# A change to a kernel

A Trainium2 kernel in raw Bass. Each change is traced through the code before it is run; then its result is given, and at the end why.

## The inputs

From the reference program:

~~~python
kernel_name = 'mk_flamingo_gated_d1_seqx_r4_e7b2b3'
~~~

The reference program's inputs, by name, type and shape:

~~~text
x: float32 [16, 256, 256]
ctx_1024: float32 [16, 256, 256]
g_xattn: float32 [1]
g_ffn: float32 [1]
L0_xattn_W_Q: float32 [16, 256, 16]
L0_xattn_W_K: float32 [16, 256, 16]
L0_xattn_W_V: float32 [16, 256, 16]
L0_xattn_g_w: float32 [256, 256]
L0_xattn_g_b: float32 [256]
L0_xattn_out_w: float32 [256, 256]
L0_xattn_out_b: float32 [256]
L0_ffn_Wg: float32 [256, 8]
L0_ffn_Wu: float32 [8, 256, 512]
L0_ffn_Wd: float32 [8, 512, 256]
L0_ffn_W1: float32 [256, 512]
L0_ffn_W2: float32 [512, 256]
~~~

## The kernel

This version passes the check below. Parts that the changes do not touch are left out, as marked.

~~~python
from contextlib import ExitStack
import numpy as np
import concourse.bass as bass
from concourse import mybir
F32, F16 = mybir.dt.float32, mybir.dt.float16
I32, U32 = mybir.dt.int32, mybir.dt.uint32
ALU, ACT, AX = mybir.AluOpType, mybir.ActivationFunctionType, mybir.AxisListType
P = 128
B, L, D, H = 16, 256, 256, 16
HD = D // H
T = B * L // P
KC = D // P
E, F = 8, 512
FC = F // P
CPB = L // P
WS = 256.0
QS = 16.0
LN_EPS = 1e-5
GN_EPS = 1e-5 * (QS * QS) ** 2
CAP = T * P + P
NJ = 2 * T + E
NU = (E + 1) * 4
UP, DOWN = 0, 2 * (E + 1)
UNROLL = 4
class Idx:
    def __init__(self, c, i=None):
        self.c, self.i = c, i
    def at(self, n, k=0):
        v = n * self.c + k
        return v if self.i is None else self.i * (UNROLL * n) + v
    def per(self, m, n, k=0):
        v = n * (self.c // m) + k
        return v if self.i is None else self.i * (UNROLL // m * n) + v
    def slot(self, n):
        return self.c % n
    def __add__(self, k):
        return Idx(self.c + k, self.i)
def tables():
# ... lines 39 to 42 left out
    scale = base[None, :] ** power[:, None]
# ... lines 44 to 65 left out
    before = (np.arange(P)[:, None] < np.arange(P)[None, :])
    e8 = np.arange(E)
    c32 = [cos.reshape(P, -1), sin.reshape(P, -1), smask.reshape(P, -1), tri, np.eye(P),
           np.tile(e8, (P, 1)), np.tile(e8 * CAP, (P, 1)), np.arange(P)[:, None],
# ... lines 70 to 75 left out
NQKVG = 4 * D
WA = dict(qkvg=KC * NQKVG, out=KC * D, gate=KC * E)
def cuts(widths):
    at, out = 0, {}
    for name, n in widths.items():
        out[name] = slice(at, at + n)
        at += n
    return out, at
def build(nc, x_d, ctx_d, wa_d, bias_d, gains_d, wf_d, c32_d, c16_d, out_d):
# ... lines 85 to 90 left out
    by_expert = nc.dram_tensor("rows_by_expert", [E * CAP, D], F32).ap()
    answers = nc.dram_tensor("answers", [NJ * P, D], F32).ap()
    with ExitStack() as ctx:
        def sb(name, shape, dt=F32, c=ctx):
            return c.enter_context(nc.sbuf_tensor(name, shape, dt))
        def ps(name, shape, dt=F32, c=ctx):
            return c.enter_context(nc.psum_tensor(name, shape, dt))
        def sem(name):
            return ctx.enter_context(nc.semaphore(name))
        def wait(eng, s, value):
            if not isinstance(value, int) or value > 0:
                eng.wait_ge(s, value)
        X = sb("X", [P, T, D])
        XT = sb("XT", [P, T, 2, KC, P], F16)
        WFH = sb("WFH", [P, NU, F], F16)
        WFL = sb("WFL", [P, NU, F], F16)
# ... lines 107 to 109 left out
        IDX = sb("IDX", [P, T, 2])
        POS = sb("POS", [P, T, 2])
        GAP = sb("GAP", [P, T])
        seen = sb("seen", [P, 2, E], F16)
        shift = CPB * 4 * D
        def const(name):
            c = cut32[name]
            return c32[:, c.start - shift:c.stop - shift]
        def const16(name):
            return c16[:, cut16[name]]
        with ExitStack() as c1:
            s1 = lambda name, shape, dt=F32: sb(name, shape, dt, c1)
            rot = s1("rot", [P, 2, CPB, 2 * D])
            WAH = s1("WAH", [P, na], F16)
            WAL = s1("WAL", [P, na], F16)
# ... lines 125 to 129 left out
            QKC = s1("QKC", [P, na - KC * NQKVG])
            swp = s1("swp", [P, 2 * D])
            q4 = s1("q4", [P, 2, H, 4, HD], F16)
            QT = s1("QT", [P, H // 2, P], F16)
            KT = s1("KT", [P, H // 2, P], F16)
            sim = s1("sim", [P, H, P])
            V = s1("V", [P, 2, H // 2, 4, HD])
            rT = s1("rT", [P, KC, P])
            sq = s1("sq", [P, D])
            G = s1("G", [P, 2, D])
# ... lines 140 to 142 left out
            VS = s1("VS", [P, 2, D], F16)
# ... lines 144 to 146 left out
            NPW = H + 2
# ... lines 148 to 167 left out
            bVG = ps("bVG", [P, 2 * D], F32, c1)
            bQT = ps("bQT", [P, H // 2, P], F16, c1)
            bS = [ps(f"bS{a}", [P, 4, P], F32, c1) for a in range(2)]
            bR = ps("bR", [P, 2 * D], F32, c1)
            bY = ps("bY", [P, 2 * D], F32, c1)
# ... lines 173 to 187 left out
            rstd = sem("rstd")
            nm1, nm2 = sem("nm1"), sem("nm2")
            xn_done, xn2_done = sem("xn_done"), sem("xn2_done")
# ... lines 191 to 195 left out
            hi4, lo4, dup4 = sem("hi4"), sem("lo4"), sem("dup4")
# ... lines 197 to 202 left out
            pv = sem("pv")
            sq_done, rg_done, y_done = sem("sq_done"), sem("rg_done"), sem("y_done")
            ss_done = sem("ss_done")
            yt, x2t = sem("yt"), sem("x2t")
# ... lines 207 to 212 left out
            rk_done, pos_f = sem("rk_done"), sem("pos_f")
            scat = [sem(f"scat{k}") for k in range(4)]
            w_scaled, w_hi, w_lo = sem("w_scaled"), sem("w_hi"), sem("w_lo")
            FIRST, LAST = -4, 37
            LOOP = (8, 28)
            LN1, XN, PROJ, ROT, SCORE, PV, YY, YT, OUT, XN2, X2T, ROUTE, SCAT = (
                4, 3, 2, 1, 0, -1, -2, -3, -4, -4, -5, -6, -6)
            def steps(eng, step):
                def straight(s):
                    step(lambda k: Idx(s + k) if 0 <= s + k < T else None, s)
                for s in range(FIRST, LOOP[0]):
                    straight(s)
                with eng.Fori(0, (LOOP[1] - LOOP[0]) // UNROLL) as i:
                    for u in range(UNROLL):
                        step(lambda k, u=u: Idx(LOOP[0] + u + k, i), None)
                for s in range(LOOP[1], LAST + 1):
                    straight(s)
            def so_far(stages, tile_of, s):
                if s is not None:
                    return sum(min(max(s + k + 1, 0), T) for k in stages)
                z = [tile_of(k) for k in stages]
                return z[0].i * (UNROLL * len(z)) + sum(k.c + 1 for k in z)
            def heads_of(a):
                return a.rearrange("p (g a e) -> p g a e", a=2, e=HD)
            def unit_of(tile_of, s):
                if s is None:
                    return tile_of(LN1)
                return Idx(s - FIRST) if 0 <= s - FIRST < NU else None
            def stat_step(tile_of, s):
                if s is None:
                    return tile_of(LN1)
                return Idx(s - FIRST) if s - FIRST < T + 8 else None
# ... lines 245 to 272 left out
            def _(pool):
                nc.gpsimd.memset(pexp[:, :], -0.5).then_inc(prep_p, 1)
                nc.gpsimd.memset(pin[:, :, :], 1.0).then_inc(prep_p, 1)
                nc.gpsimd.memset(V[:, :, :, :, :], 0.0).then_inc(prep_p, 1)
                pool.wait_ge(prep_p, 2)
                def step(tile_of, s):
                    t = tile_of(ROT)
                    if t is not None:
                        pool.wait_ge(rots, t.at(1, 1))
                        nc.gpsimd.tensor_tensor(QKC[:, 0:2 * D], QKC[:, 0:2 * D], swp[:, :], ALU.add
                                                ).then_inc(rotated, 1)
                    n = stat_step(tile_of, s)
                    if n is not None and (n.i is not None or n.c >= 1):
                        m = n + -1
                        pool.wait_ge(var_ready, m.at(1, 1))
                        for k, used in ((XN, xn_done), (XN2, xn2_done)):
                            if tile_of(k - 2) is not None:
                                pool.wait_ge(used, tile_of(k - 2).at(1, 1))
                        nc.gpsimd.tensor_tensor(pout[:, m.slot(2), :], pin[:, m.slot(2), :], pexp[:, :],
                                                ALU.pow).then_inc(rstd, 1)
                    c = tile_of(SCAT)
                    if c is not None:
                        pool.wait_ge(pos_done, c.at(1, 1))
                        pool.wait_ge(xn2_done, c.at(1, 1))
                    t = tile_of(YY)
                    if t is not None:
                        pool.wait_ge(rg_done, t.at(1, 1))
                        pool.wait_ge(rstd, n.at(1))
                        nc.gpsimd.tensor_tensor(
                            y[:, t.slot(2), :].rearrange("p (h e) -> p h e", h=H),
                            y[:, t.slot(2), :].rearrange("p (h e) -> p h e", h=H),
                            pout[:, (n + -1).slot(2), 0:H].unsqueeze(2).to_broadcast([P, H, HD]),
                            ALU.mult).then_inc(y_done, 1)
                    t = c
                    if t is not None:
                        for k in range(2):
                            pool.indirect_dma_start(
                                by_expert[:, :], bass.IndirectOffsetOnAxis(ap=posi[:, t.slot(4), k:k + 1], axis=0),
                                xn2[:, t.slot(4), :], None).then_inc(scat[t.slot(4)], 16)
                    t = tile_of(ROT)
                    if t is not None and t.c % 2 == 0:
                        pool.wait_ge(vs_hi, t.per(2, 1, 1))
                        nc.gpsimd.tensor_tensor(heads_of(VS[:, 1, :]), V[:, t.slot(2), :, 0::3, :], heads_of(VS[:, 0, :]), ALU.subtract
                                                ).then_inc(vs_done, 1)
                    u = unit_of(tile_of, s)
                    if u is not None:
                        pool.wait_ge(w_hi, u.at(1, 1))
                        nc.gpsimd.tensor_tensor(WFL[:, bass.ds(u.at(1), 1), :].rearrange("p o n -> p (o n)"),
                                                stage[:, u.slot(2), :],
                                                WFH[:, bass.ds(u.at(1), 1), :].rearrange("p o n -> p (o n)"),
                                                ALU.subtract).then_inc(w_lo, 1)
                steps(pool, step)
                for k in range(4):
                    pool.wait_ge(scat[k], 2 * 16 * (T // 4))
            @block.scalar
            def _(act):
# ... lines 329 to 335 left out
                def step(tile_of, s):
# ... lines 337 to 352 left out
                    if w is not None:
# ... lines 354 to 358 left out
                        for a, at in ((0, q4[:, 0, :, 0::2, :]), (1, q4[:, 1, :, 0:2, :])):
                            nc.scalar.activation(at, r[:, a].unsqueeze(2).to_broadcast([P, H, 2, HD]),
                                                 ACT.Copy).then_inc(hi4, 1)
                    t = tile_of(PV)
                    if t is not None:
                        act.wait_ge(pvt, t.at(1, 1))
                        wait(act, pv, t.at(1))
                        nc.scalar.activation(rT[:, :, :], bRT, ACT.Copy).then_inc(rt_out, 1)
                    if w is not None:
                        act.wait_ge(proj_vg, w.at(1, 1))
                        wait(act, pvt, w.at(1, -1))
                        nc.scalar.activation(V[:, w.slot(2), :, 0::3, :], heads_of(bVG[:, 0:D]), ACT.Copy,
                                             scale=1.0 / WS).then_inc(v_done, 1)
                        if w.c % 2 == 0:
                            act.wait_ge(v_done, w.at(1, 1))
                            wait(act, stated, w.per(2, 1))
                            nc.scalar.activation(heads_of(VS[:, 0, :]), V[:, w.slot(2), :, 0::3, :], ACT.Copy
                                                 ).then_inc(vs_hi, 1)
                    r, t = tile_of(X2T), tile_of(YT)
                    if r is not None:
                        act.wait_ge(x2t, r.at(1, 1))
                    if t is not None:
                        act.wait_ge(yt, t.at(1, 1))
                        wait(act, outp, t.at(1))
                        nc.scalar.activation(ys[:, 0], bY[:, 0:D].rearrange("p (k n) -> p k n", k=KC),
                                             ACT.Copy).then_inc(y_hi, 1)
                    if r is not None:
                        nc.scalar.activation(XT[:, bass.ds(r.at(1), 1), 0].rearrange("p o k n -> p (o k n)"),
                                             bY[:, D:2 * D], ACT.Copy).then_inc(x2_hi, 1)
                    t = tile_of(PV)
                    if t is not None:
                        act.wait_ge(pv, t.at(1, 1))
                        wait(act, ss_done, t.at(1))
                        nc.scalar.activation(sq[:, :], ret, ACT.Square).then_inc(sq_done, 1)
                    if w is not None:
                        wait(act, rg_done, w.at(1, -1))
                        nc.scalar.activation(G[:, w.slot(2), :], bVG[:, D:2 * D], ACT.Silu, scale=1.0 / WS
                                             ).then_inc(g_done, 1)
                    t = tile_of(XN2)
                    if t is not None:
                        act.wait_ge(nm2, t.at(1, 1))
                        wait(act, scat[t.slot(4)], t.per(4, 32))
                        nc.scalar.activation(xn2[:, t.slot(4), :], X[:, bass.ds(t.at(1), 1), :].rearrange("p o d -> p (o d)"),
                                             ACT.Identity, bias=nm[:, 1, t.slot(2):t.slot(2) + 1],
                                             scale=pout[:, (n + -1).slot(2), H:H + 1]).then_inc(xn2_done, 1)
                    t = tile_of(XN)
                    if t is not None:
                        act.wait_ge(nm1, t.at(1, 1))
                        wait(act, t1, t.at(1, -1))
                        nc.scalar.activation(xn[:, t.slot(2), :], X[:, bass.ds(t.at(1), 1), :].rearrange("p o d -> p (o d)"),
                                             ACT.Identity, bias=nm[:, 0, t.slot(2):t.slot(2) + 1],
                                             scale=pout[:, (n + -1).slot(2), H + 1:H + 2]).then_inc(xn_done, 1)
                    u = unit_of(tile_of, s)
                    if u is not None:
# ... lines 413 to 421 left out
            def _(dve):
# ... lines 423 to 425 left out
                for k in range(KC):
                    vec.tensor_reduce(vmean[:, k, :], wv[:, k, 2], AX.X, ALU.add).then_inc(prep_v, 1)
                dve.wait_ge(prep_v, 2)
                for k in range(KC):
# ... lines 430 to 460 left out
                def row(a, t):
                    return a[:, bass.ds(t.at(1), 1), :].rearrange("p o d -> p (o d)")
                def group(a, t):
                    return a[:, bass.ds(t.at(1, -3), 4), :]
                def mask_round(t, r):
                    dve.wait_ge(scored, t.at(2, r + 1))
                    wait(dve, pvt if r else pvh, t.at(1))
                    for a in range(2):
                        vec.tensor_tensor(sim[:, 8 * r + a:8 * r + 8:2, :], bS[a][:, :, :],
                                          const("tri").unsqueeze(1).to_broadcast([P, 4, P]), ALU.mult
                                          ).then_inc(masked, 1)
                def step(tile_of, s):
# ... lines 473 to 498 left out
                    if r is not None:
                        dve.wait_ge(top8, r.at(1, 1))
                        vec.tensor_tensor(gap1[:, r.slot(4):r.slot(4) + 1], m8[:, 1:2], m8[:, 0:1], ALU.subtract
                                          ).then_inc(gap_done, 1)
                        vec.max_index(i8[:, :], m8[:, :], bY[:, D:D + E]).then_inc(top_ix, 1)
                    if m is not None and t is not None:
                        vec.bn_stats(st6[:, 1, :], row(X, t)).then_inc(stats_in, 1)
# ... lines 506 to 508 left out
                    if m is not None and p is not None:
                        dve.wait_ge(ss_done, p.at(1, 1))
                        z = vec.tensor_scalar(pin[:, m.slot(2), 0:H], pin[:, m.slot(2), 0:H], 1.0 / HD, GN_EPS,
                                              ALU.mult, ALU.add)
# ... lines 513 to 524 left out
                    if r is not None:
                        dve.wait_ge(one_done, r.at(1, 1))
                        vec.scalar_tensor_tensor(out=hot[:, :], in0=const("e8"), scalar=ix[:, r.slot(4), 1:2],
                                                 in1=one1[:, :], op0=ALU.is_equal, op1=ALU.add).then_inc(hot_done, 1)
                    if m is not None:
                        if t is not None or q is not None:
                            for k, w_ in ((1, t), (0, q)):
                                if w_ is not None:
                                    vec.bn_aggr(mv[:, k, w_.slot(2), :], st6[:, k, :]).then_inc(aggr, 1)
                            dve.wait_ge(aggr, so_far((LN1 - 1, OUT), tile_of, s))
                            for k, w_ in ((1, t), (0, q)):
                                if w_ is not None:
                                    z = vec.tensor_scalar(pin[:, m.slot(2), H + 1 - k:H + 2 - k],
                                                          mv[:, k, w_.slot(2), 1:2], LN_EPS, None, ALU.add)
                        z.then_inc(var_ready, 1)
                    c = tile_of(SCORE)
                    if c is not None and c.c % 2 == 0:
                        dve.wait_ge(stated, c.per(2, 1, 1))
                        dve.wait_ge(rotated, w.at(1, 1) if w is not None else T)
                        vec.tensor_tensor(Sm, bSt, const("smask"), ALU.mult).then_inc(sm_done, 1)
                        dve.wait_ge(sm_done, c.per(2, 1, 1))
                        wait(dve, qs_done, c.per(2, 1))
                        vec.tensor_copy(S4[:, 0, :], Sm).then_inc(s4_hi, 1)
                        dve.wait_ge(s4_hi, c.per(2, 1, 1))
                        vec.tensor_tensor(S4[:, 1, :], Sm, S4[:, 0, :], ALU.subtract).then_inc(s4_done, 1)
                    if w is not None:
                        dve.wait_ge(hi4, w.at(2, 2))
                        rr = QKC[:, 0:2 * D].rearrange("p (a h e) -> p a h e", a=2, h=H)
                        for a, slot in ((0, 1), (1, 2)):
                            vec.tensor_tensor(q4[:, a, :, slot, :], rr[:, a], q4[:, a, :, 0, :], ALU.subtract
                                              ).then_inc(lo4, 1)
                        for a, slot in ((0, 1), (1, 2)):
                            dve.wait_ge(lo4, w.at(2, a + 1))
                            vec.tensor_copy(q4[:, a, :, 3, :], q4[:, a, :, slot, :]).then_inc(dup4, 1)
                    if c is not None:
                        mask_round(c, 0)
                    if r is not None:
                        dve.wait_ge(ranked, r.at(1, 1))
                        vec.tensor_tensor(rk[:, :], bY[:, D + E:D + 2 * E], const("ebase"), ALU.add
                                          ).then_inc(rk_done, 1)
                        wait(dve, seen_done, r.at(1))
                        vec.tensor_tensor(seen[:, (r + 1).slot(2), :], seen[:, r.slot(2), :], hot[:, :], ALU.add
                                          ).then_inc(seen_done, 1)
                    t = tile_of(PV)
                    if t is not None:
                        dve.wait_ge(pv, t.at(1, 1))
                        dve.wait_ge(sq_done, t.at(1, 1))
                        dve.wait_ge(g_done, t.at(1, 1))
                        wait(dve, yt, t.at(1, -1))
                        vec.tensor_tensor(y[:, t.slot(2), :], ret, G[:, t.slot(2), :], ALU.mult
                                          ).then_inc(rg_done, 1)
                        vec.tensor_reduce(pin[:, n.slot(2), 0:H], sq[:, :].rearrange("p (h e) -> p h e", h=H),
                                          AX.X, ALU.add).then_inc(ss_done, 1)
                    if r is not None:
                        dve.wait_ge(rk_done, r.at(1, 1))
                        for k in range(2):
                            vec.scalar_tensor_tensor(out=junk[:, k, :], in0=const("e8"),
                                                     scalar=ix[:, r.slot(4), k:k + 1], in1=rk[:, :],
                                                     op0=ALU.is_equal, op1=ALU.mult,
                                                     accum_out=pos2[:, r.slot(4), k:k + 1]).then_inc(pos_f, 1)
                    t = tile_of(YT)
                    if t is not None:
                        dve.wait_ge(y_hi, t.at(1, 1))
                        if tile_of(X2T) is not None:
                            dve.wait_ge(x2_hi, tile_of(X2T).at(1, 1))
                        vec.tensor_tensor(ys[:, 1], bY[:, 0:D].rearrange("p (k n) -> p k n", k=KC), ys[:, 0],
                                          ALU.subtract).then_inc(y_lo, 1)
                    t = tile_of(X2T)
                    if t is not None:
# ... lines 594 to 598 left out
                    if r is not None:
                        dve.wait_ge(pos_f, r.at(2, 2))
                        wait(dve, scat[r.slot(4)], r.per(4, 32))
                        vec.tensor_copy(posi[:, r.slot(4), :], pos2[:, r.slot(4), :]).then_inc(pos_done, 1)
                        if r.c % 4 == 3:
                            vec.tensor_copy(group(POS, r), pos2[:, :, :])
                    for k, (off, done, used) in enumerate(((XN, nm1, xn_done), (XN2, nm2, xn2_done))):
                        t = tile_of(off)
                        if t is not None:
                            dve.wait_ge(rstd, n.at(1))
                            wait(dve, used, t.at(1, -1))
                            vec.scalar_tensor_tensor(
                                out=nm[:, k, t.slot(2):t.slot(2) + 1], in0=mv[:, k, t.slot(2), 0:1], scalar=-1.0,
                                in1=pout[:, (n + -1).slot(2), H + 1 - k:H + 2 - k],
                                op0=ALU.mult, op1=ALU.mult).then_inc(done, 1)
                    if c is not None:
                        mask_round(c, 1)
                    t = tile_of(PROJ)
                    if t is not None:
                        dve.wait_ge(proj_qk, t.at(1, 1))
                        wait(dve, hi4, t.at(2))
                        k = t.c % 2
                        vec.tensor_tensor(QKC[:, 0:2 * D], bQK[:, :], rot[:, 0, k, :], ALU.mult
# ... lines 622 to 631 left out
            def _(pe):
                mm = nc.tensor.matmul
                def three(out, parts, first=True, last=True):
                    ops = [(sh, mh) for sh, sl, mh, ml in parts] + \
                          [(sh, ml) for sh, sl, mh, ml in parts] + [(sl, mh) for sh, sl, mh, ml in parts]
                    for k, (st, mo) in enumerate(ops):
                        z = mm(out, st, mo, start=first and k == 0, stop=last and k == len(ops) - 1)
                    return z
                def wa(name, k, a=0, b=None):
                    n = (cuta[name].stop - cuta[name].start) // KC
                    lo = cuta[name].start + k * n
                    b = n if b is None else b
                    return WAH[:, lo + a:lo + b], WAL[:, lo + a:lo + b]
                pe.wait_ge(prep_v, 4)
                pe.wait_ge(dve_chain, 12)
                pe.wait_ge(prep_p, 3)
                def slots_transposed(a, done):
                    src = q4[:, a].rearrange("p (g b) j e -> p g (b j e)", b=2)
                    for g in range(H // 2):
                        z = nc.tensor.transpose(bQT[:, g, :], src[:, g, :], const16("ident"))
                    z.then_inc(done, 1)
                def score_round(t, r):
                    wait(pe, masked, t.at(4, 2 * r))
                    for g in range(4):
                        for a in range(2):
                            q = slice(64 * a, 64 * a + 64)
                            z = mm(bS[a][:, g, :], KT[q, 4 * r + g, :], QT[q, 4 * r + g, :],
                                   start=True, stop=True)
                    z.then_inc(scored, 1)
                def step(tile_of, s):
# ... lines 662 to 667 left out
                            nc.tensor.transpose(bT[:, k, :], xn[:, t.slot(2), P * k:P * k + P], const("ident"))
# ... lines 669 to 684 left out
                    if w is not None:
                        pe.wait_ge(dup4, w.at(2, 2))
                        wait(pe, kt_out, w.at(1))
                        wait(pe, sm_done, (w + 1).per(2, 1))
                        slots_transposed(0, qt)
                    t = tile_of(OUT)
                    if t is not None:
                        pe.wait_ge(y_lo, t.at(1, 1))
                        if tile_of(ROUTE) is not None:
                            pe.wait_ge(x2_lo, tile_of(ROUTE).at(1, 1))
                        three(bY[:, 0:D], [(ys[:, 0, k], ys[:, 1, k], *wa("out", k)) for k in range(KC)], last=False)
                        mm(bY[:, 0:D], const16("ones"), biasw[:, D:2 * D], start=False, stop=True).then_inc(outp, 1)
                    t = tile_of(ROUTE)
                    if t is not None:
# ... lines 699 to 721 left out
                                           VS[:, a, 32 * g:32 * g + 32], start=a == 0, stop=a == 1)
                            z.then_inc(stated, 1)
                        score_round(w, 0)
                    if p is not None:
                        for c in range(KC):
                            pe.wait_ge(masked, p.at(4, 2 + 2 * c))
                            for a in range(2):
                                for k in range(4):
                                    g = 4 * c + k
                                    z = mm(bRT[32 * k:32 * k + 32, c, :],
                                           V[:, p.slot(2), g, 2 * a:2 * a + 2, :].rearrange("p a e -> p (a e)"),
                                           sim[:, 2 * g + a, :], start=p.c % 2 == 0 and c == 0 and a == 0,
                                           stop=c == 1 and a == 1)
                            z.then_inc(pvt if c else pvh, 1)
                    t = tile_of(ROUTE)
                    if t is not None:
                        pe.wait_ge(hot_done, t.at(1, 1))
                        wait(pe, seen_done, t.at(1))
                        mm(bY[:, D + E:D + 2 * E], const16("before"), hot[:, :], start=True, stop=False)
                        mm(bY[:, D + E:D + 2 * E], const16("ones"), seen[:, t.slot(2), :], start=False, stop=True
                           ).then_inc(ranked, 1)
                    t, r = tile_of(YT), tile_of(X2T)
                    if t is not None or r is not None:
                        a = tile_of(OUT)
                        if a is not None:
                            pe.wait_ge(x2_done, a.at(1, 1))
                        a = tile_of(ROUTE)
                        if a is not None:
                            pe.wait_ge(rk_done, a.at(1, 1))
                    if t is not None:
                        pe.wait_ge(y_done, t.at(1, 1))
                        for k in range(KC):
                            z = nc.tensor.transpose(bY[:, P * k:P * k + P], y[:, t.slot(2), P * k:P * k + P],
                                                    const("ident"))
                        z.then_inc(yt, 1)
                    if r is not None:
                        pe.wait_ge(xn2_done, r.at(1, 1))
                        for k in range(KC):
                            z = nc.tensor.transpose(bY[:, D + P * k:D + P * k + P], xn2[:, r.slot(4), P * k:P * k + P],
                                                    const("ident"))
                        z.then_inc(x2t, 1)
                    if p is not None:
                        pe.wait_ge(rt_out, p.at(1, 1))
                        for c in range(KC):
                            z = nc.tensor.transpose(ret[:, P * c:P * c + P], rT[:, c, :], const("ident"))
                        z.then_inc(pv, 1)
                    if w is not None:
                        score_round(w, 1)
                    t = tile_of(PROJ)
                    if t is not None:
                        wait(pe, g_done, t.at(1))
                        three(bVG[:, 0:D], [(xcs[:, 0, KC + k], xcs[:, 1, KC + k], *wa("qkvg", k, 2 * D, 3 * D))
                                            for k in range(KC)])
# ... lines 775 to 779 left out
        NS = 4
        E0, E1 = NS, NS + NJ
        NP = T + NJ
        with ExitStack() as c2:
# ... lines 784 to 823 left out
            LOAD, XTR, UPS, HTR, DNS = 4, 2, 1, 0, -1
            CF = E1 + 1
            STEPS = (-4, CF + T)
            LOOPS = ((8, 72), (E1 + 4, E1 + 24))
            def steps2(eng, step, between=lambda: None):
                def kind(p):
                    return "routed" if E0 <= p < E1 else "shared"
                def straight(s):
                    step(lambda k: (Idx(s + k), kind(s + k)) if 0 <= s + k < NP else (None, None),
                         Idx(s - CF) if 0 <= s - CF < T else None)
# ... lines 834 to 846 left out
            def routed(p):
                return p + -E0
            def shared(p, first):
                return p if first else p + -NJ
            def token_tile(p):
                return shared(p, p.i is None and p.c < E0)
# ... lines 853 to 888 left out
                def place(m):
                    wait(pool, mixed, m.at(1, -3))
                    wait(pool, posg_done, m.at(1))
                    nc.gpsimd.tensor_copy(posg[:, m.slot(4), :],
                                          posk[:, bass.ds(m.at(1), 1), :].rearrange("p o d -> p (o d)")
                                          ).then_inc(posg_done, 1)
                def gather(m):
                    for a in range(2):
                        pool.indirect_dma_start(Y12[:, m.slot(4), a, :], None, answers[:, :],
                                                bass.IndirectOffsetOnAxis(ap=posg[:, m.slot(4), a:a + 1], axis=0)
                                                ).then_inc(y12[m.slot(4)], 16)
# ... lines 900 to 941 left out
                def link(op):
                    n[0] += 1
                    op.then_inc(ch, 1)
                    dve.wait_ge(ch, n[0])
                part = const("part")
                dve.wait_ge(counted, 1)
                vec.scalar_tensor_tensor(out=zrow[:, :], in0=cnt[:, :], scalar=part, in1=const("ebase"),
                                         op0=ALU.add, op1=ALU.add).then_inc(zrows_known, 1)
# ... lines 950 to 956 left out
                link(vec.scalar_tensor_tensor(out=delta[:, :], in0=cs[:, :], scalar=float(P), in1=const("ebase"),
                                              op0=ALU.mult, op1=ALU.subtract))
# ... lines 959 to 986 left out
                def row(a, t):
                    return a[:, bass.ds(t.at(1), 1), :].rearrange("p o d -> p (o d)")
# ... lines 989 to 1021 left out
                def turn():
                    pe.wait_ge(tiles_known, 1)
                    row = xg_t[0:1, :, :].rearrange("p k n -> p (k n)")
                    for k in range(2):
                        z = mm(row[:, k * NJ:k * NJ + NJ], tj[0:NJ, 3 + k:4 + k], const("ident")[0:NJ, 0:NJ],
                               start=True, stop=True)
                    z.then_inc(turned, 1)
                turn()
                def expert(p, kind):
                    if kind == "shared":
                        return 2 * E
                    j = routed(p)
                    e = pe.value_load(ints[0:1, bass.ds(j.at(1, NJ), 1)], min_val=0, max_val=E - 1)
                    return e * 2
                def unit(a, u):
                    return a[:, bass.ds(u, 1), :].rearrange("p o n -> p (o n)")
# ... lines 1038 to 1046 left out
                            z = nc.tensor.transpose(xg_t[:, k, :], xg[:, j.slot(4), P * k:P * k + P], const("ident"))
# ... lines 1048 to 1093 left out
def kernel(x, ctx_1024, g_xattn, g_ffn, L0_xattn_W_Q, L0_xattn_W_K, L0_xattn_W_V, L0_xattn_g_w, L0_xattn_g_b,
# ... lines 1095 to 1097 left out
    def heads(w):
        return np.asarray(w).transpose(1, 0, 2).reshape(D, D)
    def rows(w):
        w = np.asarray(w)
        return w.reshape(KC, P, w.shape[1]).transpose(1, 0, 2).reshape(P, -1)
# ... lines 1103 to 1115 left out
    args = [nc.dram_tensor(n, a.shape, mybir.dt.from_np(a.dtype), kind="ExternalInput").ap()
            for n, a in arrays.items()]
    out = nc.dram_tensor("out", (B, L, D), F32, kind="ExternalOutput").ap()
# ... lines 1119 to 1122 left out
~~~

## The check

Each version is built for the chip and then run in the instruction-level simulator with its race detector on. The run must end, and the outputs must be finite and agree with the reference within bounds. A version can fail by a data race, a semaphore race, a deadlock, NaN or inf, wrong values, a read of memory that it has not written, or a refusal by the build. The simulator fills memory that was never written with NaN and refuses most reads of bytes that still belong to an earlier tile.

## Change 1, to the kernel above

~~~diff
--- before.py
+++ after.py
@@ -290,10 +290,6 @@
                                 pool.wait_ge(used, tile_of(k - 2).at(1, 1))
                         nc.gpsimd.tensor_tensor(pout[:, m.slot(2), :], pin[:, m.slot(2), :], pexp[:, :],
                                                 ALU.pow).then_inc(rstd, 1)
-                    c = tile_of(SCAT)
-                    if c is not None:
-                        pool.wait_ge(pos_done, c.at(1, 1))
-                        pool.wait_ge(xn2_done, c.at(1, 1))
                     t = tile_of(YY)
                     if t is not None:
                         pool.wait_ge(rg_done, t.at(1, 1))
@@ -303,24 +299,32 @@
                             y[:, t.slot(2), :].rearrange("p (h e) -> p h e", h=H),
                             pout[:, (n + -1).slot(2), 0:H].unsqueeze(2).to_broadcast([P, H, HD]),
                             ALU.mult).then_inc(y_done, 1)
-                    t = c
-                    if t is not None:
-                        for k in range(2):
-                            pool.indirect_dma_start(
-                                by_expert[:, :], bass.IndirectOffsetOnAxis(ap=posi[:, t.slot(4), k:k + 1], axis=0),
-                                xn2[:, t.slot(4), :], None).then_inc(scat[t.slot(4)], 16)
                     t = tile_of(ROT)
                     if t is not None and t.c % 2 == 0:
                         pool.wait_ge(vs_hi, t.per(2, 1, 1))
                         nc.gpsimd.tensor_tensor(heads_of(VS[:, 1, :]), V[:, t.slot(2), :, 0::3, :], heads_of(VS[:, 0, :]), ALU.subtract
                                                 ).then_inc(vs_done, 1)
-                    u = unit_of(tile_of, s)
+                    u = unit_of(tile_of, s + -1 if s is not None else None)
                     if u is not None:
+                        u = u if s is not None else u + -1
                         pool.wait_ge(w_hi, u.at(1, 1))
+                        c = tile_of(SCAT)
+                        if c is not None:
+                            pool.wait_ge(pos_done, c.at(1, 1))
+                            pool.wait_ge(xn2_done, c.at(1, 1))
                         nc.gpsimd.tensor_tensor(WFL[:, bass.ds(u.at(1), 1), :].rearrange("p o n -> p (o n)"),
                                                 stage[:, u.slot(2), :],
                                                 WFH[:, bass.ds(u.at(1), 1), :].rearrange("p o n -> p (o n)"),
                                                 ALU.subtract).then_inc(w_lo, 1)
+                    t = tile_of(SCAT)
+                    if t is not None:
+                        if u is None:
+                            pool.wait_ge(pos_done, t.at(1, 1))
+                            pool.wait_ge(xn2_done, t.at(1, 1))
+                        for k in range(2):
+                            pool.indirect_dma_start(
+                                by_expert[:, :], bass.IndirectOffsetOnAxis(ap=posi[:, t.slot(4), k:k + 1], axis=0),
+                                xn2[:, t.slot(4), :], None).then_inc(scat[t.slot(4)], 16)
                 steps(pool, step)
                 for k in range(4):
                     pool.wait_ge(scat[k], 2 * 16 * (T // 4))
@@ -374,6 +378,15 @@
                             wait(act, stated, w.per(2, 1))
                             nc.scalar.activation(heads_of(VS[:, 0, :]), V[:, w.slot(2), :, 0::3, :], ACT.Copy
                                                  ).then_inc(vs_hi, 1)
+                    t = tile_of(PV)
+                    if t is not None:
+                        act.wait_ge(pv, t.at(1, 1))
+                        wait(act, ss_done, t.at(1))
+                        nc.scalar.activation(sq[:, :], ret, ACT.Square).then_inc(sq_done, 1)
+                    if w is not None:
+                        wait(act, rg_done, w.at(1, -1))
+                        nc.scalar.activation(G[:, w.slot(2), :], bVG[:, D:2 * D], ACT.Silu, scale=1.0 / WS
+                                             ).then_inc(g_done, 1)
                     r, t = tile_of(X2T), tile_of(YT)
                     if r is not None:
                         act.wait_ge(x2t, r.at(1, 1))
@@ -385,15 +398,6 @@
                     if r is not None:
                         nc.scalar.activation(XT[:, bass.ds(r.at(1), 1), 0].rearrange("p o k n -> p (o k n)"),
                                              bY[:, D:2 * D], ACT.Copy).then_inc(x2_hi, 1)
-                    t = tile_of(PV)
-                    if t is not None:
-                        act.wait_ge(pv, t.at(1, 1))
-                        wait(act, ss_done, t.at(1))
-                        nc.scalar.activation(sq[:, :], ret, ACT.Square).then_inc(sq_done, 1)
-                    if w is not None:
-                        wait(act, rg_done, w.at(1, -1))
-                        nc.scalar.activation(G[:, w.slot(2), :], bVG[:, D:2 * D], ACT.Silu, scale=1.0 / WS
-                                             ).then_inc(g_done, 1)
                     t = tile_of(XN2)
                     if t is not None:
                         act.wait_ge(nm2, t.at(1, 1))
@@ -537,6 +541,13 @@
                                     z = vec.tensor_scalar(pin[:, m.slot(2), H + 1 - k:H + 2 - k],
                                                           mv[:, k, w_.slot(2), 1:2], LN_EPS, None, ALU.add)
                         z.then_inc(var_ready, 1)
+                    if r is not None:
+                        dve.wait_ge(ranked, r.at(1, 1))
+                        vec.tensor_tensor(rk[:, :], bY[:, D + E:D + 2 * E], const("ebase"), ALU.add
+                                          ).then_inc(rk_done, 1)
+                        wait(dve, seen_done, r.at(1))
+                        vec.tensor_tensor(seen[:, (r + 1).slot(2), :], seen[:, r.slot(2), :], hot[:, :], ALU.add
+                                          ).then_inc(seen_done, 1)
                     c = tile_of(SCORE)
                     if c is not None and c.c % 2 == 0:
                         dve.wait_ge(stated, c.per(2, 1, 1))
@@ -547,34 +558,8 @@
                         vec.tensor_copy(S4[:, 0, :], Sm).then_inc(s4_hi, 1)
                         dve.wait_ge(s4_hi, c.per(2, 1, 1))
                         vec.tensor_tensor(S4[:, 1, :], Sm, S4[:, 0, :], ALU.subtract).then_inc(s4_done, 1)
-                    if w is not None:
-                        dve.wait_ge(hi4, w.at(2, 2))
-                        rr = QKC[:, 0:2 * D].rearrange("p (a h e) -> p a h e", a=2, h=H)
-                        for a, slot in ((0, 1), (1, 2)):
-                            vec.tensor_tensor(q4[:, a, :, slot, :], rr[:, a], q4[:, a, :, 0, :], ALU.subtract
-                                              ).then_inc(lo4, 1)
-                        for a, slot in ((0, 1), (1, 2)):
-                            dve.wait_ge(lo4, w.at(2, a + 1))
-                            vec.tensor_copy(q4[:, a, :, 3, :], q4[:, a, :, slot, :]).then_inc(dup4, 1)
                     if c is not None:
                         mask_round(c, 0)
-                    if r is not None:
-                        dve.wait_ge(ranked, r.at(1, 1))
-                        vec.tensor_tensor(rk[:, :], bY[:, D + E:D + 2 * E], const("ebase"), ALU.add
-                                          ).then_inc(rk_done, 1)
-                        wait(dve, seen_done, r.at(1))
-                        vec.tensor_tensor(seen[:, (r + 1).slot(2), :], seen[:, r.slot(2), :], hot[:, :], ALU.add
-                                          ).then_inc(seen_done, 1)
-                    t = tile_of(PV)
-                    if t is not None:
-                        dve.wait_ge(pv, t.at(1, 1))
-                        dve.wait_ge(sq_done, t.at(1, 1))
-                        dve.wait_ge(g_done, t.at(1, 1))
-                        wait(dve, yt, t.at(1, -1))
-                        vec.tensor_tensor(y[:, t.slot(2), :], ret, G[:, t.slot(2), :], ALU.mult
-                                          ).then_inc(rg_done, 1)
-                        vec.tensor_reduce(pin[:, n.slot(2), 0:H], sq[:, :].rearrange("p (h e) -> p h e", h=H),
-                                          AX.X, ALU.add).then_inc(ss_done, 1)
                     if r is not None:
                         dve.wait_ge(rk_done, r.at(1, 1))
                         for k in range(2):
@@ -582,6 +567,16 @@
                                                      scalar=ix[:, r.slot(4), k:k + 1], in1=rk[:, :],
                                                      op0=ALU.is_equal, op1=ALU.mult,
                                                      accum_out=pos2[:, r.slot(4), k:k + 1]).then_inc(pos_f, 1)
+                    t = tile_of(PV)
+                    if t is not None:
+                        dve.wait_ge(pv, t.at(1, 1))
+                        dve.wait_ge(g_done, t.at(1, 1))
+                        wait(dve, yt, t.at(1, -1))
+                        vec.tensor_tensor(y[:, t.slot(2), :], ret, G[:, t.slot(2), :], ALU.mult
+                                          ).then_inc(rg_done, 1)
+                        dve.wait_ge(sq_done, t.at(1, 1))
+                        vec.tensor_reduce(pin[:, n.slot(2), 0:H], sq[:, :].rearrange("p (h e) -> p h e", h=H),
+                                          AX.X, ALU.add).then_inc(ss_done, 1)
                     t = tile_of(YT)
                     if t is not None:
                         dve.wait_ge(y_hi, t.at(1, 1))
@@ -613,6 +608,15 @@
                                 op0=ALU.mult, op1=ALU.mult).then_inc(done, 1)
                     if c is not None:
                         mask_round(c, 1)
+                    if w is not None:
+                        dve.wait_ge(hi4, w.at(2, 2))
+                        rr = QKC[:, 0:2 * D].rearrange("p (a h e) -> p a h e", a=2, h=H)
+                        for a, slot in ((0, 1), (1, 2)):
+                            vec.tensor_tensor(q4[:, a, :, slot, :], rr[:, a], q4[:, a, :, 0, :], ALU.subtract
+                                              ).then_inc(lo4, 1)
+                        for a, slot in ((0, 1), (1, 2)):
+                            dve.wait_ge(lo4, w.at(2, a + 1))
+                            vec.tensor_copy(q4[:, a, :, 3, :], q4[:, a, :, slot, :]).then_inc(dup4, 1)
                     t = tile_of(PROJ)
                     if t is not None:
                         dve.wait_ge(proj_qk, t.at(1, 1))
@@ -722,6 +726,13 @@
                                            VS[:, a, 32 * g:32 * g + 32], start=a == 0, stop=a == 1)
                             z.then_inc(stated, 1)
                         score_round(w, 0)
+                    t = tile_of(ROUTE)
+                    if t is not None:
+                        pe.wait_ge(hot_done, t.at(1, 1))
+                        wait(pe, seen_done, t.at(1))
+                        mm(bY[:, D + E:D + 2 * E], const16("before"), hot[:, :], start=True, stop=False)
+                        mm(bY[:, D + E:D + 2 * E], const16("ones"), seen[:, t.slot(2), :], start=False, stop=True
+                           ).then_inc(ranked, 1)
                     if p is not None:
                         for c in range(KC):
                             pe.wait_ge(masked, p.at(4, 2 + 2 * c))
@@ -733,13 +744,6 @@
                                            sim[:, 2 * g + a, :], start=p.c % 2 == 0 and c == 0 and a == 0,
                                            stop=c == 1 and a == 1)
                             z.then_inc(pvt if c else pvh, 1)
-                    t = tile_of(ROUTE)
-                    if t is not None:
-                        pe.wait_ge(hot_done, t.at(1, 1))
-                        wait(pe, seen_done, t.at(1))
-                        mm(bY[:, D + E:D + 2 * E], const16("before"), hot[:, :], start=True, stop=False)
-                        mm(bY[:, D + E:D + 2 * E], const16("ones"), seen[:, t.slot(2), :], start=False, stop=True
-                           ).then_inc(ranked, 1)
                     t, r = tile_of(YT), tile_of(X2T)
                     if t is not None or r is not None:
                         a = tile_of(OUT)
@@ -748,12 +752,6 @@
                         a = tile_of(ROUTE)
                         if a is not None:
                             pe.wait_ge(rk_done, a.at(1, 1))
-                    if t is not None:
-                        pe.wait_ge(y_done, t.at(1, 1))
-                        for k in range(KC):
-                            z = nc.tensor.transpose(bY[:, P * k:P * k + P], y[:, t.slot(2), P * k:P * k + P],
-                                                    const("ident"))
-                        z.then_inc(yt, 1)
                     if r is not None:
                         pe.wait_ge(xn2_done, r.at(1, 1))
                         for k in range(KC):
@@ -765,6 +763,12 @@
                         for c in range(KC):
                             z = nc.tensor.transpose(ret[:, P * c:P * c + P], rT[:, c, :], const("ident"))
                         z.then_inc(pv, 1)
+                    if t is not None:
+                        pe.wait_ge(y_done, t.at(1, 1))
+                        for k in range(KC):
+                            z = nc.tensor.transpose(bY[:, P * k:P * k + P], y[:, t.slot(2), P * k:P * k + P],
+                                                    const("ident"))
+                        z.then_inc(yt, 1)
                     if w is not None:
                         score_round(w, 1)
                     t = tile_of(PROJ)
~~~

### Trace

1. Hunks in diff order.
 - Pool: the `pos_done`/`xn2_done` waits and the two scatters move to the end of the step. The `WFL` subtraction runs one unit later (`stage`, `WFH`, `w_hi`, `w_lo`).
 - ACT: the Square of `ret` into `sq`, and the Silu of `bVG` into `G`, move ahead of the `x2t`/`yt` waits and the `bY` copies.
 - DVE: `rk`/`seen` move ahead of the SCORE block, the `pos2` pair ahead of PV, and the `q4` low and duplicate slots to after `mask_round(c, 1)`. In PV, the `sq_done` wait moves from before the `ret` multiply to after it.
 - PE: the rank matmuls on `bY[:, D + E:D + 2 * E]` move ahead of the PV matmuls. The `y` transposes move behind the `x2t` transposes and `ret`.

2. Pool unit lag. Straight s = -4 gives `unit_of(tile_of, -5)`, and -5 - FIRST = -1, so None. At s = -3, u = 0; at s = 7, u = 10. The first loop trip has LN1 tile 12, minus 1 = 11. The last loop step, s = 27, gives 30; s = 28 gives 31; s = 32 gives 35 = NU - 1; s = 33 gives None. All 36 units are covered once, in order, and LAST = 37 leaves room. `w_hi` for u is then one ACT step older than before, so Pool cannot wait on ACT's future. The loader of `stage` is left out; a two-slot buffer needs unit u - 2 freed at unit u, and Pool frees it at step s - 1.

3. Scatters. For s from 0 to 32 both u and SCAT can exist, and the waits sit before the `WFL` op. `SCAT` at s = 6 is tile 0, u = 9: `pos_done` ≥ 1 and `xn2_done` ≥ 1 are waited before the DMA. At s = 33..37, u is None and the `if u is None` branch waits. At s = 37 the tile is 31. Each slot receives 8 tiles × 32 = 256 = `2 * 16 * (T // 4)`. Every DMA keeps its two waits.

4. Does Pool's YY multiply lose an ordering with the removed waits? It reads `y` and `pout`. `pool.wait_ge(rg_done, t.at(1, 1))` and `pool.wait_ge(rstd, n.at(1))` order both producers; `pos_done` concerned `posi` alone. Nothing else depended on it.

5. PE rank move. At s = 10, ROUTE is tile 4: `hot_done` ≥ 5 and `seen_done` ≥ 4. DVE issues `hot` before `var_ready`, and its next new wait is `ranked` ≥ 5. PE gets there after `score_round(w, 0)`, whose `masked` ≥ 4·10 comes from DVE step 9 (w read as SCORE, since DVE's mask of tile c waits `scored` in the same step). No DVE item of step 10 after `ranked` is needed by PE before the rank. No cycle. PE next touches `bY` only after `pe.wait_ge(rk_done, a.at(1, 1))`, so the DVE read of the rank is complete.

6. `seen` and `pos2`. At r = 4 DVE writes `seen` slot 1 while PE reads slot 0 for rank 4; rank 3, which read slot 1, is below `ranked` ≥ 5. The `pos2` pair waits `rk_done` first. Both orders hold.

7. The `q4` work goes last. At s = 10, DVE masks tile 10 (needing `scored` 21, then 22), then makes the low slots for tile 11 (w read as ROT from the `rotated` wait). PE needs `dup4` for tile 11 only at step 11. `QKC` is overwritten by PROJ directly afterwards; both `lo4` reads are complete by `dve.wait_ge(lo4, w.at(2, a + 1))` with a = 1. The line setting w is left out, but the printed waits fit only this reading.

8. PE transposes and ACT. At s = 10: X2T tile 5 is written first, then `ret` for tile 9, then YT tile 7. Could ACT read `bY` for `x2_hi` while PE writes the other half of that bank? ACT waits `x2t` and then `yt` before either read when both tiles exist, so both writes are done. With one tile absent, its transposes are absent too. DVE's `y_lo` waits `y_hi` and also `x2_hi`.

9. Deadlock around G. ACT at s = 10 does Square for tile 9, then Silu for tile 11 waiting `rg_done` ≥ 10, which DVE raises for tile 9 in step 10. DVE needs `pv` ≥ 10, `g_done` ≥ 10 (tiles to 9, ACT step 8) and `yt` ≥ 8 (tile 7, PE step 10). That `yt` needs `xn2_done` ≥ 6 (ACT step 9), `y_done` ≥ 8 and `rk_done` ≥ 5 (earlier in DVE). None waits on this Silu, so the chain ends.

10. Rewriting of `ret`. At s = 32 w is absent, so `masked` from `score_round` is not waited. DVE's multiply of tile 30 (step 31) precedes `mask_round(31, 1)`, and PE's second PV half waits `masked` ≥ 128. `ret` for tile 31 follows it. The write cannot meet the old read.

11. Now the two readers of `ret` in one step. ACT: `act.wait_ge(pv, t.at(1, 1))`, `wait(act, ss_done, t.at(1))`, then Square from `ret`. DVE: `dve.wait_ge(pv, t.at(1, 1))`, `dve.wait_ge(g_done, t.at(1, 1))`, `wait(dve, yt, t.at(1, -1))`, then the multiply from `ret`. Before the change DVE also held `sq_done` ≥ t + 1, so Square had finished. Does anything still order them?
 - `g_done` ≥ 10 at s = 10 is met by ACT step 8, before Square of tile 9.
 - `yt` ≥ 8 comes from PE, which needs nothing from this Square.
 - `ss_done` ≥ 9 on ACT is DVE's previous step.
 - `rg_done` is waited by ACT only after the Square has been issued.
 So once `pv` and `yt` have come, both reads may run at once.

12. Is read against read a fault? The bytes are not altered, so values stay right in a plain memory model. But `ret` is the same PSUM region for both, over the same partitions. The Trainium skill on PSUM says ScalarE and VectorE on one bank and quadrant collide even when both only read, and that colliding readers get wrong data. The kernel carries a matching guard: DVE waits `x2_hi` before `y_lo`, though `y_lo` reads only `bY[:, 0:D]` and `x2_hi` reads the other half of that bank. That wait has no data dependence visible in the printed `y_lo`; it separates two readers of one bank. The removed `sq_done` position did the same for `ret`.

13. The reduce itself. `sq` is read after `dve.wait_ge(sq_done, t.at(1, 1))`, so its value is ordered. The fault concerns only the multiply beside the Square.

14. Weighing. Slots, counts and cross-engine waits of the reordered blocks hold, and no cycle appears. The one new unordered pair is ACT Square with DVE multiply on the bank of `ret`, met from the first PV tile at s = 1 onward. The likely failure is a PSUM bank conflict from the race detector. The doubt is whether the detector counts two reads as a conflict; if it does not, the version should pass.

Verdict before the run: it fails with a data race (chance of passing: 36 in 100).

### Result

The version failed with a data race.

~~~text
PsumBankConflict: PSUM bank conflict (core 0): DVE READ(bR) and the earlier Activation READ(bR) both use PSUM bank 6, partitions 0-31, and nothing orders them: the earlier instruction is Activation instruction #40 and engine DVE is only synchronized with Activation instructions through #37.
Prior Instruction I-744 : ACT Activation wait:S[pv]>=1 out=[dt.float32@sq_set:[[256, 128], [1, 256]]] in=[dt.float32@bR_set+256:[[512, 128], [1, 256]], 0, 1, 0] func=ActivationFunctionType.Square  update:S[sq_done]++1
Current Instruction I-1604 : DVE TensorTensor wait:S[g_done]>=1 out=[dt.float32@y_set:[[512, 128], [1, 256]]] in=[dt.float32@bR_set+256:[[512, 128], [1, 256]], dt.float32@G_set:[[512, 128], [1, 256]]] op=AluOpType.mult  update:S[rg_done]++1
~~~

## Trying a fix

Steps 11 and 12 found this fault. Activation #40 is the Square that reads `bR`; the DVE multiply knows Activation only through #37 and meets it on bank 6, partitions 0-31. The repair has to put `sq_done` ahead of the multiply again.

~~~diff
--- before.py
+++ after.py
@@ -571,9 +571,9 @@
                     if t is not None:
                         dve.wait_ge(pv, t.at(1, 1))
+                        dve.wait_ge(sq_done, t.at(1, 1))
                         dve.wait_ge(g_done, t.at(1, 1))
                         wait(dve, yt, t.at(1, -1))
                         vec.tensor_tensor(y[:, t.slot(2), :], ret, G[:, t.slot(2), :], ALU.mult
                                           ).then_inc(rg_done, 1)
-                        dve.wait_ge(sq_done, t.at(1, 1))
                         vec.tensor_reduce(pin[:, n.slot(2), 0:H], sq[:, :].rearrange("p (h e) -> p h e", h=H),
                                           AX.X, ALU.add).then_inc(ss_done, 1)
~~~

The Square of tile t completes before the DVE multiply of tile t, and the reduce stays behind the same wait. No deadlock arises: the Square needs `pv` and the previous `ss_done`, and stands ahead of the Silu that waits `rg_done`. The remaining risk is a hidden fault, likely in the left-out loader of `stage` or in another `bY` access. The printed waits of the other moved blocks hold, so passing is likely. Chance of passing: 88 in 100.

The patched version passed the check.

The run confirms that `sq_done` ahead of the multiply orders the two reads of `ret`; the patched version was not run on a chip. The patch cures the fault. It gives up the overlap of the Square with the multiply, the part of change 1 that had moved this wait; every other move stays. The try's sentence that the repair has to put `sq_done` ahead of the multiply is too strong: the rule asks only that a wait order the two reads, whichever comes first. The forecast's worry about the loader of `stage` was a guess at left-out lines.

## Why change 1 failed

The Trainium skill's PSUM page gives the rule: a ScalarE and a VectorE access to one bank and quadrant must be ordered, reads included. In the starting kernel, `dve.wait_ge(sq_done, t.at(1, 1))` before the multiply supplied that order.

A run on a chip would be at fault whenever the reads overlap: the skill reports `PSUM_COLLISION`, status 1004 and mostly wrong data for such a pair. This kernel was not run on a chip.

The trace in hindsight. The verdict before the run was right. Step 11 decided it, by finding no remaining wait between Square and multiply; step 12 supplied the read-against-read rule. The result settles the doubt in step 14: the detector does count two reads.

Step 3 is false in "For s from 0 to 32 both u and SCAT can exist": SCAT is -6, so its first tile comes at s = 6 and the range is 6 to 32. Its count of 256 holds.

Steps 5, 7, 9 and 10 rest partly on an inferred meaning of `w`, and step 2 on an assumed loader of `stage`, as those lines are left out. The patched version keeps those moves and passed, which agrees with the readings but does not print the lines.

To carry over. When a wait moves past an instruction that reads PSUM, check whether it also kept another engine's access to the same bank and quadrant apart, even where both only read and no data passes between the two.
